# A change to a kernel

A Trainium2 kernel in raw Bass. Each change is traced through the code before it is run; then its result is given, and at the end why.

## The inputs

From the reference program:

~~~python
kernel_name = 'mk_flamingo_gated_d4_seqx_r8_96be85'
~~~

The reference program's inputs, by name, type and shape:

~~~text
x: float32 [4, 256, 256]
ctx_1024: float32 [4, 256, 128]
g_xattn: float32 [4]
g_ffn: float32 [4]
L0_xattn_Wq: float32 [128, 128]
L0_xattn_bq: float32 [128]
L0_xattn_Wk: float32 [128, 128]
L0_xattn_bk: float32 [128]
L0_ffn_gate_w: float32 [64, 256]
L0_ffn_w_gate: float32 [64, 256, 128]
L0_ffn_w_up: float32 [64, 256, 128]
L0_ffn_w_down: float32 [64, 128, 256]
L1_xattn_in_proj_w: float32 [256, 128]
L1_xattn_conv_w: float32 [256, 4]
L1_xattn_conv_b: float32 [256]
L1_xattn_x_proj_w: float32 [40, 256]
L1_xattn_dt_proj_w: float32 [256, 8]
L1_xattn_dt_proj_b: float32 [256]
L1_xattn_A_log: float32 [256, 16]
L1_xattn_D: float32 [256]
L1_ffn_A: float32 [64, 16, 256]
L1_ffn_B: float32 [64, 256, 16]
L1_ffn_W: float32 [256, 256]
L1_ffn_bias: float32 [256]
L2_xattn_Wq: float32 [256, 2048]
L2_xattn_Wk: float32 [128, 2048]
L2_xattn_Wv: float32 [128, 2048]
L2_xattn_Wo: float32 [2048, 256]
L2_xattn_gq: float32 [128]
L2_xattn_gk: float32 [128]
L2_ffn_Wr: float32 [8, 256]
L2_ffn_Wg: float32 [8, 176, 256]
L2_ffn_Wu: float32 [8, 176, 256]
L2_ffn_Wd: float32 [8, 256, 176]
L2_ffn_Wsg: float32 [352, 256]
L2_ffn_Wsu: float32 [352, 256]
L2_ffn_Wsd: float32 [256, 352]
L3_xattn_in_proj_w: float32 [256, 128]
L3_xattn_conv_w: float32 [256, 1, 4]
L3_xattn_conv_b: float32 [256]
L3_xattn_x_proj_w: float32 [40, 256]
L3_xattn_dt_proj_w: float32 [256, 8]
L3_xattn_dt_proj_b: float32 [256]
L3_xattn_A_log: float32 [256, 16]
L3_xattn_D: float32 [256]
L3_ffn_gate_w: float32 [32, 256]
L3_ffn_Wg: float32 [32, 256, 96]
L3_ffn_Wu: float32 [32, 256, 96]
L3_ffn_Wd: float32 [32, 96, 256]
L3_ffn_cWg: float32 [16, 256, 128]
L3_ffn_cWu: float32 [16, 256, 128]
L3_ffn_cWd: float32 [16, 128, 256]
~~~

## The kernel

This version passes the check below. Parts that the changes do not touch are left out, as marked.

~~~python
from contextlib import ExitStack
import concourse.bass as bass
from concourse import mybir
F32 = mybir.dt.float32
BF16 = mybir.dt.bfloat16
I32 = mybir.dt.int32
U32 = mybir.dt.uint32
ALU = mybir.AluOpType
ACT = mybir.ActivationFunctionType
AX_X = mybir.AxisListType.X
ds = bass.ds
P = 128
B, S, D = 4, 256, 256
C = 128
T = B * S
NT = T // P
HD = D // P
TPB = S // P
HALF = 512
# ... lines 20 to 22 left out
SSM_AT = 16800
ARENA = 32768
# ... lines 25 to 41 left out
def flamingo_kernel(nc, A, out):
    with ExitStack() as ctx:
        def sb(name, shape, dt=F32):
            return ctx.enter_context(nc.sbuf_tensor(name, shape, dt))
# ... lines 46 to 48 left out
        bank = [ctx.enter_context(nc.psum_tensor(f"bank{i}", [P, HALF], F32)) for i in range(8)]
# ... lines 50 to 53 left out
        ident = sb("ident", [P, P])
# ... lines 55 to 62 left out
        def area(at, *shape):
            n = 1
            for k in shape:
                n *= k
            assert at + n <= ARENA, (at, n)
            v = arena[:, at:at + n]
            if len(shape) == 2:
                v = v.rearrange("p (a b) -> p a b", a=shape[0])
            elif len(shape) == 3:
                v = v.rearrange("p (a b c) -> p a b c", a=shape[0], b=shape[1])
            return v
# ... lines 74 to 97 left out
        def prep_sp(sp):
# ... lines 99 to 105 left out
            sp.dma_start(gates[:, 0, :], A["g_xattn"].rearrange("(a n) -> a n", a=1).to_broadcast([P, LAYERS])).then_inc(s_ld_g, 16)
            sp.dma_start(gates[:, 1, :], A["g_ffn"].rearrange("(a n) -> a n", a=1).to_broadcast([P, LAYERS])).then_inc(s_ld_g, 16)
# ... lines 108 to 114 left out
        def prep_pe(pe, first, last_group):
            if first == 0:
                pe.wait_ge(s_const, 2)
            for n in range(first, last_group):
                blocks, dst = prep_groups[n]
                if n == 0:
                    pe.wait_ge(s_ld_ctx, 16)
# ... lines 122 to 128 stand in the diff
                at = 0
                for src in blocks:
                    rows = src.shape[0]
# ... lines 132 to 134 left out
        def prep_act(act, first, last_group):
            for n in range(first, last_group):
                blocks, dst = prep_groups[n]
                act.wait_ge(s_prep_t, n + 1)
                nc.scalar.copy(dst, bank[n % 2][0:dst.shape[0], 0:dst.shape[1]]).then_inc(s_prep, 1)
# ... lines 140 to 183 left out
        DI, DS, DR, DC = 256, 16, 8, 4
        HC = DI // P
        NB = 4
        GB = DS // NB
        GROUPS = B * GB * HC
        PAD = 4 + S
        bc_rows = nc.dram_tensor("bc_rows", [2, B, 2 * DS, S], F32, kind="Internal").ap()
        ssm_y = sb("ssm_y", [P, 2, B, HC, S])
        at = SSM_AT
# ... lines 193 to 202 left out
        at = ssm_tmp
# ... lines 204 to 221 left out
        s_ld_ssm = sem("s_ld_ssm")
# ... lines 223 to 240 left out
        s_ssm_sum = sem("s_ssm_sum")
# ... lines 242 to 248 stand in the diff
            ([dt_rows[:, m, c, :] for m in range(2) for c in range(HC)], dtT[:, :, :].rearrange("p a b -> p (a b)")),
        ]
        def ssm_loads_sp(sp):
            for m, name in enumerate(SSM):
# ... lines 253 to 260 left out
                    (ssm_A[:, m, :, :], A[name + "A_log"].rearrange("(c p) n -> p c n", p=P)),
# ... lines 262 to 269 stand in the diff
        def ssm_bank(i):
            return bank[4 + i]
        def ssm_in_pe(pe, m):
            if m:
                pe.wait_ge(s_ssm_y, B * HC)
                pe.wait_ge(s_f0_ye, PAIRS)
# ... lines 276 to 281 left out
        def ssm_in_act(act, m):
            if m:
                act.wait_ge(s_ssm_sum, GROUPS)
# ... lines 285 to 294 left out
        def ssm_in_dve(dve, m):
# ... lines 296 to 302 stand in the diff
            v = ssm_v[:, c, :].rearrange("p (b l) -> p b l", b=B)
# ... lines 304 to 327 left out
        def ssm_dt_act(act, m):
# ... lines 329 to 333 left out
            for c in range(HC):
                nc.scalar.activation(ssm_y[:, m, :, c, :], ssm_u[:, c, :].rearrange("p (b l) -> p b l", b=B), ACT.Copy,
                                     scale=ssm_par[:, 2, m, c:c + 1])
                for h in range(2):
                    cols = slice(h * HALF, (h + 1) * HALF)
                    act.wait_ge(s_sp_dtp, 4 * m + 2 * c + h + 1)
                    bias = ssm_par[:, 1, m, c:c + 1]
# ... lines 341 to 369 left out
        def ssm_load_sp(sp, m, b, g):
            n = m * B * GB + b * GB + g
            sp.wait_ge(s_ssm_in, HC * (n - 1))
            sp.wait_ge(s_ssm_hC, HC * (n - 1))
            if g == 0 and isinstance(b, int) and b == 0:
                sp.wait_ge(s_sp_bc, 16 * (m + 1))
                sp.wait_ge(s_sp_done, m + 1)
            for k in range(2):
                ssm_row_sp(sp, m, b, g, k)
# ... lines 379 to 395 left out
        def ssm_in_product(dve, m, b, j):
            g, c = j // HC, j % HC
            q = m * GROUPS + b * GB * HC + j
            turns = (m * B + b) * (GB // 2) + g // 2
            dve.wait_ge(s_ssm_B[g % 2], turns * 16 + 16)
            if not (isinstance(b, int) and m == 0 and b == 0 and j < 1):
                dve.wait_ge(s_ssm_h, q)
            nc.vector.tensor_tensor(ssm_in.rearrange("p (n l) -> p n l", n=NB),
                                    ssm_B[:, g % 2, :].rearrange("p (n l) -> p n l", n=NB),
                                    ssm_du[:, c, ds(b * S, S)].unsqueeze(1).to_broadcast([P, NB, S]),
                                    ALU.mult).then_inc(s_ssm_in, 1)
        def ssm_scan(dve, m, b, j):
            q = m * GROUPS + b * GB * HC + j
            dve.wait_ge(s_ssm_in, q + 1)
            dve.wait_ge(s_ssm_decay, q + 1)
            if not (isinstance(b, int) and m == 0 and b == 0 and j < 2):
                dve.wait_ge(s_ssm_hC, q - 1)
            nc.vector.tensor_tensor_scan(ssm_h[:, j % 2, :], ssm_decay[:, j % 2, :], ssm_in, 0.0,
                                         ALU.mult, ALU.add).then_inc(s_ssm_h, 1)
# ... lines 415 to 459 left out
        def ssm_out_dve(dve, m, b):
            for c in range(HC):
                dve.wait_ge(s_ssm_red, b * GB * HC + (GB - 1) * HC + c + 1)
                row = ssm_y[:, m, ds(b, 1), c, :].rearrange("p a l -> p (a l)")
                nc.vector.tensor_tensor(row, row, ssm_acc[:, c, :], ALU.add).then_inc(s_ssm_red_y, 1)
# ... lines 465 to 632 left out
        PAIRS = E0 // 2
        RING, WRING, TURN = 4, 8, 8
# ... lines 635 to 638 left out
        at = 0
# ... lines 640 to 689 left out
        s_f0_w = [sem(f"s_f0_w{r}") for r in range(WRING)]
# ... lines 691 to 716 left out
        share, spent, f0_work = sum(cost) / PAIRS, 0.0, [[] for n in range(PAIRS)]
# ... lines 718 to 916 left out
            def step(n, r, m):
                act.wait_ge(s_f0_T, n + 1)
                if n >= 2:
                    act.wait_ge(s_f0_gu, n - 1)
                nc.scalar.copy(f0_xgT[:, m, :], bank[m][:, :]).then_inc(s_f0_xgT, 1)
# ... lines 922 to 1048 left out
        l1_free = F0_W + NT * S
# ... lines 1050 to 1059 left out
        s_l1_ld = sem("s_l1_ld")
# ... lines 1061 to 1064 left out
        s_l1_mv = sem("s_l1_mv")
# ... lines 1066 to 1080 left out
        def turn_pe(pe, groups, banks, written, copied, loads={}):
            for n, (blocks, dst) in enumerate(groups):
                if n in loads:
                    (loaded, base), count = loads[n]
                    pe.wait_ge(loaded, base + count)
                if n >= 2:
                    pe.wait_ge(copied[0], copied[1] + n - 1)
                at = 0
                for src in blocks:
                    rows = src.shape[0]
                    last = nc.tensor.transpose(bank[banks[n % 2]][0:src.shape[1], at:at + rows], src, ident[0:rows, 0:rows])
                    at += rows
                last.then_inc(written[0], 1)
        def turn_act(act, groups, banks, written, copied):
            for n, (blocks, dst) in enumerate(groups):
                act.wait_ge(written[0], written[1] + n + 1)
                nc.scalar.copy(dst, bank[banks[n % 2]][0:dst.shape[0], 0:dst.shape[1]]).then_inc(copied[0], 1)
# ... lines 1098 to 1183 left out
            def add(i):
                dve.wait_ge(s_l1_out, i + 1)
                V.scalar_tensor_tensor(out=x[:, i, :], in0=bank[i % 2][:, 0:D], scalar=tanh_g[:, 1, 1:2], in1=x[:, i, :],
                                       op0=ALU.mult, op1=ALU.add).then_inc(s_l1_x, 1)
                norm_stats(dve, (i,), s_l1_x, i + 1)
# ... lines 1189 to 1210 left out
        H, HB = 16, 4
        L2_SCALE_EPS = EPS * P
        at = l1_free + 2 * AR + K1 * A1
# ... lines 1214 to 1244 left out
        s_x_wo_ld = sem("s_x_wo_ld")
        s_x_wk = [(s_f0_w[4 + r], 48 * PAIRS // WRING) for r in range(2)]
        s_x_vo = [(s_f0_w[6 + r], 48 * PAIRS // WRING) for r in range(2)]
        (s_x_K, s_x_Kc, s_x_ksq, s_x_kve, s_x_rk, s_x_khat, s_x_kt, s_x_kTc, s_x_q, s_x_qc, s_x_qsq, s_x_ss,
         s_x_qve, s_x_rq, s_x_S, s_x_top, s_x_max, s_x_exp, s_x_inv, s_x_M, s_x_Pt, s_x_PTc, s_x_O, s_x_Oc, s_x_wo,
         s_x_add) = (sem("s_x_" + n) for n in (
# ... lines 1251 to 1253 left out
        def after(eng, sem_, value):
            if not (isinstance(value, int) and value <= 0):
                if isinstance(sem_, tuple):
# ... lines 1257 to 1262 stand in the diff
            sp.dma_start(x_gqk[:, 0:1], A["L2_xattn_gq"].rearrange("(p a) -> p a", a=1)).then_inc(s_x_g, 16)
# ... lines 1264 to 1280 left out
            def head(i, k):
                h = i * HB + k
                if beyond(h + 2):
                    return
                sp.wait_ge(s_x_K, 2 * h + 2)
                load_k(h + 2, k % 2)
                sp.wait_ge(s_x_q, 2 * h + 2)
# ... lines 1288 to 1303 stand in the diff
                for p in range(2):
# ... lines 1305 to 1336 left out
            def keys_turn(g, r):
                pe.wait_ge(s_x_khat, g + 1)
                for n in range(2):
# ... lines 1340 to 1344 left out
                    for t in range(4):
                        last = nc.tensor.transpose(bank[n][:, t * P:(t + 1) * P], x_k[:, NT * r + 4 * n + t, :], ident[:, :])
                    last.then_inc(s_x_kt, 1)
            def piece(i, k, b):
# ... lines 1349 to 1354 stand in the diff
                    queries(h + 1, r, 1, turns)
                elif b == 1:
# ... lines 1357 to 1365 left out
            def scores(s, h, r, b):
                if b % 2 == 0:
                    pe.wait_ge(s_x_qc, 2 * h + b // 2 + 1)
                    pe.wait_ge(s_x_kTc, 2 * h + b // 2 + 1)
# ... lines 1370 to 1401 left out
            def step(i, k, b, ago=2):
                h = i * HB + k
                s = i * (HB * B) + (k * B + b)
                scores(s, h, k % 2, b)
                if ago >= 1:
                    turned(s - 1, (b - 1) % B)
                if ago >= 2:
                    back = b < 2
                    project_out(s - 2, h - back, (k - back) % 2, (b - 2) % B)
                piece(i, k, b)
                if ago >= 1:
                    mixed(s - 1, (b - 1) % B)
            pe.wait_ge(s_l1_mv, NT)
# ... lines 1415 to 1417 left out
# ... lines 1418 to 1433 stand in the diff
            mixed(end - 1, B - 1)
            project_out(end - 1, H - 1, (H - 1) % 2, B - 1)
        def x_act(act):
            def keys_copy(g, r, banks):
                for p in range(2):
                    act.wait_ge(s_x_K, 2 * g + p + 1)
                    after(act, s_x_kt, 2 * g - 2)
                    nc.scalar.copy(x_k[:, NT * r + 4 * p:NT * r + 4 * p + 4, :],
                                   bank[banks[p]][:, :].rearrange("p (t n) -> p t n", t=4)).then_inc(s_x_Kc, 1)
            def keys_squares(g, r, n):
                act.wait_ge(s_x_Kc, 2 * g + n + 1)
                after(act, s_x_kve, g)
                for t in range(4 * n, 4 * n + 4):
                    last = nc.scalar.activation(x_ksq[:, t, :], x_k[:, NT * r + t, :], ACT.Square,
                                                accum_out=x_kss[:, t:t + 1])
                last.then_inc(s_x_ksq, 1)
            def queries_copy(g, r, n):
                act.wait_ge(s_x_q, 2 * g + n + 1)
                after(act, s_x_S, 4 * g - (4 if n else 6))
                nc.scalar.copy(x_qT[:, r, n * HALF:(n + 1) * HALF], bank[2][:, :]).then_inc(s_x_qc, 1)
# ... lines 1454 to 1457 left out
            def wv_copy(g):
                after(act, s_x_vT, g + 1)
                after(act, s_x_M, g)
                nc.scalar.copy(x_wvT, bank[0][:, 0:P]).then_inc(s_x_vTc[0], 1)
# ... lines 1462 to 1466 left out
            def keys_turn_copy(g, r):
                if isinstance(g, int) and g == 0:
                    act.wait_ge(s_x_gqk, 1)
                for n in range(2):
                    act.wait_ge(s_x_kt, 2 * g + n + 1)
                    after(act, s_x_S, 4 * g - 4)
                    nc.scalar.activation(x_kT[:, r, n * HALF:(n + 1) * HALF], bank[n][:, :], ACT.Copy,
                                         scale=x_gqk[:, 0:1]).then_inc(s_x_kTc, 1)
            def piece(i, k, b):
# ... lines 1476 to 1481 stand in the diff
                    queries_copy(h + 1, r, 1)
                    if h >= 0 if isinstance(h, int) else True:
# ... lines 1484 to 1494 left out
            def turned_copy(s, b):
                act.wait_ge(s_x_Pt, s + 1)
                after(act, s_x_O, s - 1)
                nc.scalar.copy(x_PT[:, b % 2, :], bank[6][:, :]).then_inc(s_x_PTc, 1)
            def step(i, k, b, first=False):
# ... lines 1500 to 1504 left out
                for t in range(TPB):
                    last = nc.scalar.activation(x_P[:, b % 2, t * S:(t + 1) * S], bank[4 + b % 2][:, t * S:(t + 1) * S], ACT.Exp,
                                                bias=x_nb[:, b % 2, t:t + 1], scale=x_rq[:, k % 2, TPB * b + t:TPB * b + t + 1],
# ... lines 1508 to 1515 stand in the diff
            norm_act(act, 3)
# ... lines 1517 to 1532 stand in the diff
# ... lines 1533 to 1550 left out
            def add(s, b):
                dve.wait_ge(s_x_wo, s + 1)
                dve.wait_ge(s_x_inv, s + 1)
                after(dve, s_x_add, s)
                for t in range(TPB):
                    row = x[:, TPB * b + t, :]
                    last = V.scalar_tensor_tensor(out=row, in0=bank[3][:, t * D:(t + 1) * D], scalar=x_inv[:, b, t:t + 1], in1=row,
                                                  op0=ALU.mult, op1=ALU.add)
                last.then_inc(s_x_add, 1)
            def step(i, k, b, ago=2):
                h = i * HB + k
                s = i * (HB * B) + (k * B + b)
                par = b % 2
# ... lines 1564 to 1567 left out
                V.tensor_reduce(x_top[:, par, :], bank[4 + par][:, :].rearrange("p (t n) -> p t n", t=TPB), AX_X, ALU.max,
                                negate=True).then_inc(s_x_top, 1)
                dve.wait_ge(s_x_top, s + 1)
                for t in range(TPB):
                    last = V.tensor_scalar(x_nb[:, par, t:t + 1], x_top[:, par, t:t + 1],
                                           x_rq[:, k % 2, TPB * b + t:TPB * b + t + 1], None, ALU.mult)
# ... lines 1574 to 1605 stand in the diff
            inverse(end - 1, B - 1)
            add(end - 2, B - 2)
# ... lines 1608 to 1614 stand in the diff
# ... lines 1615 to 1625 left out
            def head(i, k, final=False):
# ... lines 1627 to 1666 stand in the diff
# ... lines 1667 to 1670 left out
        g_w = sb("g_w", [P, NT, E2])
        g_wT = ssm_y[0:E2, 0, :, :, :].rearrange(
            "p b c l -> p (b c l)")[:, 0:T]
# ... lines 1674 to 1709 stand in the diff
            while f < (e + 1) * F2:
# ... lines 1711 to 1809 stand in the diff
                last = V.max(g_best[:, i, :], g_p[:, i, :])
# ... lines 1811 to 1815 left out
            for i in range(NT):
                last = V.tensor_tensor(g_eq[:, i, :, :], iota_e[:, 0:E2].unsqueeze(1).to_broadcast([P, K2, E2]),
                                       g_idxf[:, i, 0:K2].unsqueeze(2).to_broadcast([P, K2, E2]), ALU.is_equal)
            dve_link(last)
# ... lines 1820 to 1852 stand in the diff
        TILES = T * K3 // P + E3
        assert TILES == E0 and F3S == P
        at = 0
        e_w = arena[:, at:at + E3 * HD * 2 * F3].rearrange(
            "p (e h n) -> p e h n", e=E3, h=HD); at += E3 * HD * 2 * F3
        e_cw = arena[:, at:at + E3S * HD * 2 * F3S].rearrange("p (e h n) -> p e h n", e=E3S, h=HD); at += E3S * HD * 2 * F3S
        e_wd = area(at, E3, D); at += E3 * D
        e_cwd = area(at, E3S, D); at += E3S * D
# ... lines 1861 to 1904 left out
        s_e_xg = [(s, 2 * 16 * PAIRS // RING) for s in s_f0_xg] + [(sem(f"s_e_xg{r}"), 0) for r in range(4, XR)]
        s_e_T, s_e_xgT, s_e_gu, s_e_sg, s_e_mul, s_e_Ht, s_e_d, s_e_ye = (
            (s, PAIRS) for s in (s_f0_T, s_f0_xgT, s_f0_gu, s_f0_sg, s_f0_h, s_f0_act, s_f0_d, s_f0_ye))
        s_e_hTc = (s_x_O, H * B)
        s_e_st = [(sem(f"s_e_st{r}"), 0) for r in range(4)]
# ... lines 1910 to 1925 stand in the diff
# ... lines 1926 to 2042 left out
            def step(t, k, turns):
                if k == 0:
                    read.clear()
                if not (static(t) and t + 1 >= TILES):
                    turn(t + 1, (k + 1) % XR, turns + (k + 1) // XR)
                if not (static(t) and t >= TILES):
                    gate_up(t, k % 4, k)
                if not (static(t) and not 0 <= t - 1 < TILES):
                    h_turn(t - 1, (k - 1) % 4)
                if not (static(t) and t < 2):
                    down(t - 2, (k - 2) % 4, k - 2)
# ... lines 2054 to 2088 left out
            def step(t, k, turns):
                if not (static(t) and t + 1 >= TILES):
                    xgT_copy(t + 1, (k + 1) % 4)
                if not (static(t) and t >= TILES):
                    silu(t, k % 4)
                if not (static(t) and not 0 <= t - 1 < TILES):
                    hT_copy(t - 1, (k - 1) % 4)
# ... lines 2096 to 2186 left out
            def step(t, k, turns):
                if not (static(t) and t >= TILES):
                    mult(t, k % 4)
                if not (static(t) and t < 2):
                    evict(t - 2, (k - 2) % 4, turns * (XR // 4) + (k - 2) // 4)
# ... lines 2192 to 2204 left out
        dve_link, pool_link, act_link = Link(nc.vector, s_dve), Link(nc.gpsimd, s_pool), Link(nc.scalar, s_act)
# ... lines 2206 to 2216 left out
        def _(pool):
# ... lines 2218 to 2224 left out
            l1_pool(pool)
# ... lines 2226 to 2231 stand in the diff
        def _(act):
# ... lines 2233 to 2272 left out
def kernel(**inputs):
# ... lines 2274 to 2284 left out
    for i, (shape, dtype) in enumerate(_OUTS):
        dt = _mybir.dt.from_np(_np.dtype(dtype))
        outs.append(nc.dram_tensor(f"out_{i}_dram", shape, dt, kind="ExternalOutput").ap())
# ... lines 2288 to 2290 left out
~~~

## The check

Each version is built for the chip and then run in the instruction-level simulator with its race detector on. The run must end, and the outputs must be finite and agree with the reference within bounds. A version can fail by a data race, a semaphore race, a deadlock, NaN or inf, wrong values, a read of memory that it has not written, or a refusal by the build. The simulator fills memory that was never written with NaN and refuses most reads of bytes that still belong to an earlier tile.

## Change 1, to the kernel above

~~~diff
--- before.py
+++ after.py
@@ -122,7 +122,7 @@
                 if n == 2:
                     pe.wait_ge(s_ld_w0, 16 * N_W0)
                 if n == 4:
-                    pe.wait_ge(s_ld_ssm, 16 * 16)
+                    pe.wait_ge(s_ld_ssm, 16 * 18)
                     pe.wait_ge(s_yT, NT // 2)
                 if n >= 2:
                     pe.wait_ge(s_prep, n - 1)
@@ -242,7 +242,13 @@
         s_ssm_y = sem("s_ssm_y")
         s_ssm_red = sem("s_ssm_red")
         s_ssm_red_y = sem("s_ssm_red_y")
+        g_wr = sb("g_wr", [8, D])
+        e_gw = sb("e_gw", [32, D])
+        g_wrT = sb("g_wrT", [P, HD, 8])
+        e_gwT = sb("e_gwT", [P, HD, 32])
         prep_groups += [
+            ([g_wr[:, h * P:(h + 1) * P] for h in range(HD)], g_wrT[:, :, :].rearrange("p h e -> p (h e)")),
+            ([e_gw[:, h * P:(h + 1) * P] for h in range(HD)], e_gwT[:, :, :].rearrange("p h e -> p (h e)")),
             ([win_rows[:, m, c, :] for m in range(2) for c in range(HC)], winT[:, :, :].rearrange("p a b -> p (a b)")),
             ([xp_rows[:, m, c * P:(c + 1) * P] for m in range(2) for c in range(HC)],
              xpT[:, :, :].rearrange("p a b -> p (a b)")),
@@ -262,8 +268,10 @@
                 ]
                 for dst, src in loads:
                     sp.dma_start(dst, src).then_inc(s_ld_ssm, 16)
+            sp.dma_start(g_wr[:, :], A["L2_ffn_Wr"]).then_inc(s_ld_ssm, 16)
+            sp.dma_start(e_gw[:, :], A["L3_ffn_gate_w"]).then_inc(s_ld_ssm, 16)
         def ssm_A_act(act):
-            act.wait_ge(s_ld_ssm, 16 * 16)
+            act.wait_ge(s_ld_ssm, 16 * 18)
             flat = ssm_A[:, :, :, :].rearrange("p m c n -> p (m c n)")
             act_link(nc.scalar.activation(flat, flat, ACT.Exp))
             nc.scalar.mul(flat, flat, -1.0).then_inc(s_A, 1)
@@ -296,7 +304,7 @@
             if m:
                 dve.wait_ge(s_ssm_sum, GROUPS)
             else:
-                dve.wait_ge(s_ld_ssm, 16 * 16)
+                dve.wait_ge(s_ld_ssm, 16 * 18)
             dve_link(nc.vector.memset(ssm_pad[:, :, 0:DC - 1], 0.0))
         def ssm_conv_dve(dve, m, c, taps):
             dve.wait_ge(s_sp_pad, 4 * m + 2 * c + 2)
@@ -1257,6 +1265,8 @@
                     eng.wait_ge(sem_[0], sem_[1] + value)
                 else:
                     eng.wait_ge(sem_, value)
+        def x_group(h):
+            return divmod(h, GB * HC)
         def beyond(g):
             return isinstance(g, int) and g >= H
         def x_sp(sp):
@@ -1288,16 +1298,13 @@
                 load_q(h + 2, k % 2)
                 sp.wait_ge(s_x_M, h + 1)
                 load_vo(h + 2, k % 2)
-            for k in range(HB):
-                ssm_load_sp(sp, 1, 0, k)
-                head(0, k)
-            with sp.Fori(1, H // HB - 1) as i:
-                for k in range(HB):
-                    ssm_load_sp(sp, 1, i, k)
-                    head(i, k)
-            for k in range(HB):
-                ssm_load_sp(sp, 1, B - 1, k)
-                head(H // HB - 1, k)
+            for g in range(3):
+                g_load_sp(sp, g)
+            for h in range(H):
+                if h % HC == 0:
+                    b, j = x_group(h)
+                    ssm_load_sp(sp, 1, b, j // HC)
+                head(h // HB, h % HB)
         def x_pe(pe):
             def keys(g, r, banks, turns):
                 after(pe, s_x_wk[r], turns * 16 + 16)
@@ -1349,6 +1356,10 @@
                 h = i * HB + k
                 r, turns = (k + 1) % 2, i * (HB // 2) + (k + 1) // 2
                 if beyond(h + 1):
+                    if b == 0:
+                        pe.wait_ge(s_x_kTc, 2 * H)
+                    if b < 3:
+                        g_turn_pe(pe, b, (0, 1))
                     return
                 if b == 0:
                     wv_turn(h + 1, r, turns)
@@ -1418,16 +1429,9 @@
             queries(0, 0, 0, 0)
             for b in range(B):
                 piece(0, -1, b)
-            for k in range(HB):
+            for h in range(H):
                 for b in range(B):
-                    step(0, k, b, ago=k * B + b)
-            with pe.Fori(1, H // HB - 1) as i:
-                for k in range(HB):
-                    for b in range(B):
-                        step(i, k, b)
-            for k in range(HB):
-                for b in range(B):
-                    step(H // HB - 1, k, b)
+                    step(h // HB, h % HB, b, ago=min(h * B + b, 2))
             end = H * B
             turned(end - 1, B - 1)
             project_out(end - 2, H - 1, (H - 1) % 2, B - 2)
@@ -1476,6 +1480,8 @@
                 h = i * HB + k
                 r = (k + 1) % 2
                 if beyond(h + 1):
+                    if b < 3:
+                        g_turn_act(act, b, (0, 1))
                     return
                 if b == 0:
                     wv_copy(h + 1)
@@ -1508,8 +1514,8 @@
                                                 accum_out=x_sum[:, b, t:t + 1])
                 last.then_inc(s_x_exp, 1)
                 piece(i, k, b)
-                if b % 2 == 0:
-                    ssm_act(act, 1, i, 2 * k + b // 2)
+                if b == 1:
+                    ssm_act(act, 1, *x_group(i * HB + k))
             keys_copy(0, 0, (4, 5))
             keys_squares(0, 0, 0)
             keys_squares(0, 0, 1)
@@ -1517,16 +1523,9 @@
             queries_copy(0, 0, 0)
             for b in range(B):
                 piece(0, -1, b)
-            for k in range(HB):
+            for h in range(H):
                 for b in range(B):
-                    step(0, k, b, first=(k == 0 and b == 0))
-            with act.Fori(1, H // HB - 1) as i:
-                for k in range(HB):
-                    for b in range(B):
-                        step(i, k, b)
-            for k in range(HB):
-                for b in range(B):
-                    step(H // HB - 1, k, b)
+                    step(h // HB, h % HB, b, first=(h == 0 and b == 0))
             turned_copy(H * B - 1, B - 1)
         def x_dve(dve):
             V = nc.vector
@@ -1574,32 +1573,25 @@
                 last.then_inc(s_x_max, 1)
                 if ago >= 1:
                     inverse(s - 1, (b - 1) % B)
-                if par:
-                    ssm_scan(dve, 1, i, 2 * k + b // 2)
-                else:
-                    ssm_in_product(dve, 1, i, 2 * k + b // 2)
+                if b == 2:
+                    ssm_in_product(dve, 1, *x_group(h))
+                elif b == 3:
+                    ssm_scan(dve, 1, *x_group(h))
                 if ago >= 2:
                     add(s - 2, (b - 2) % B)
                 if b == 1 and not beyond(h + 1):
                     krms(h + 1)
                 if b == 2 and not beyond(h + 1):
                     qrms(h + 1)
-                if b == 1 and k == 0 and not (isinstance(i, int) and i == 0):
-                    ssm_out_dve(dve, 1, i - 1)
+                if b == 1 and h and x_group(h)[1] == 0:
+                    ssm_out_dve(dve, 1, x_group(h)[0] - 1)
                 if ago >= 1:
                     mixed_copy(s - 1, (b - 1) % B)
             krms(0)
             qrms(0)
-            for k in range(HB):
+            for h in range(H):
                 for b in range(B):
-                    step(0, k, b, ago=k * B + b)
-            with dve.Fori(1, H // HB - 1) as i:
-                for k in range(HB):
-                    for b in range(B):
-                        step(i, k, b)
-            for k in range(HB):
-                for b in range(B):
-                    step(H // HB - 1, k, b)
+                    step(h // HB, h % HB, b, ago=min(h * B + b, 2))
             end = H * B
             norm_stats(dve, range(0, TPB), s_x_add, end - 3)
             norm_stats(dve, range(TPB, 2 * TPB), s_x_add, end - 2)
@@ -1608,7 +1600,6 @@
             norm_stats(dve, range(2 * TPB, 3 * TPB), s_x_add, end - 1)
             mixed_copy(end - 1, B - 1)
             add(end - 1, B - 1)
-            ssm_out_dve(dve, 1, B - 1)
             norm_stats(dve, range(3 * TPB, 4 * TPB), s_x_add, end)
         def x_pool(pool):
             def krms(g, r):
@@ -1627,40 +1618,24 @@
                 h = i * HB + k
                 if not final:
                     krms(h + 1, (k + 1) % 2)
-                ssm_out_pool(pool, 1, i, 2 * k)
-                if not final:
                     qrms(h + 1, (k + 1) % 2)
-                ssm_out_pool(pool, 1, i, 2 * k + 1)
+                ssm_out_pool(pool, 1, *x_group(h))
             krms(0, 0)
             qrms(0, 0)
-            for k in range(HB):
-                head(0, k)
-            with pool.Fori(1, H // HB - 1) as i:
-                for k in range(HB):
-                    head(i, k)
-            for k in range(HB):
-                head(H // HB - 1, k, final=(k == HB - 1))
+            for h in range(H):
+                head(h // HB, h % HB, final=(h == H - 1))
         E2, F2, FS2, K2 = 8, 176, 352, 2
         RC = E2 * F2 // P
         g_rows = [P] * RC + [min(P, FS2 - i * P) for i in range(-(-FS2 // P))]
         GC = len(g_rows)
-        at = 0
-        g_gT = area(at, GC * D); at += GC * D
-        g_uT = area(at, GC * D); at += GC * D
-        g_dT = area(at, GC, D); at += GC * D
-        g_wbc = area(at, RC, T); at += RC * T
-        g_raw = ARENA - (2 * GC * D + HD * (E2 * F2 + FS2))
-        assert at <= g_raw and SSM_AT <= g_raw
-        g_raw_g = area(g_raw, GC, D)
-        g_raw_u = area(g_raw + GC * D, GC, D)
-        g_raw_d = area(g_raw + 2 * GC * D, HD, E2 * F2 + FS2)
-        g_sg = area(g_raw, 2, HALF)
-        g_m = area(g_raw + 2 * HALF, HALF)
-        g_hT = area(g_raw + 3 * HALF, 4, HALF)
-        g_wr = sb("g_wr", [E2, D])
-        e_gw = sb("e_gw", [32, D])
-        e_gwT = sb("e_gwT", [P, HD, 32])
-        g_wrT = sb("g_wrT", [P, HD, E2])
+        g_T = area(0, 3, 3 * D)
+        g_raw = area(l1_free, 3, 3 * D)
+        at = l1_free + 3 * 3 * D
+        g_wbc = area(at, 3, T); at += 3 * T
+        g_sg = area(at, 2, HALF); at += 2 * HALF
+        g_m = area(at, HALF); at += HALF
+        g_hT = area(at, 4, HALF); at += 4 * HALF
+        assert 3 * 3 * D <= 3 * NT * P and at <= SSM_AT
         g_p = sb("g_p", [P, NT, E2])
         g_top = sb("g_top", [P, NT])
         g_sum = sb("g_sum", [P, NT])
@@ -1674,36 +1649,22 @@
         w_rows = nc.dram_tensor("w_rows", [E2, T], F32, kind="Internal").ap()
         def wait(eng, signal, value):
             eng.wait_ge(signal[0], signal[1] + value)
-        s_g_ld = (s_l1_ld, 16 * 6)
         s_g_pt = (s_l1_pt, len(l1_groups))
         s_g_prep = (s_l1_prep, len(l1_groups))
         s_g_logit = (s_l1_vec, NT)
+        s_g_exp = (s_l1_mv, NT)
         s_g_top = (s_l1_sq, NT)
-        s_g_exp = (s_l1_mv, NT)
         s_g_w = (s_l1_v, NT)
         s_g_wt = (s_l1_Pt, NT)
         s_g_wT = (s_l1_PT, NT)
         s_g_rows = (s_x_g, 48)
-        s_g_bc = (s_x_wo_ld, 0)
-        s_g_bc0 = (s_f0_w[3], 48 * PAIRS // WRING)
-        FEW = 2
         s_g_gu = (s_l1_P, NT)
         s_g_sg = (s_x_ksq, 2 * H)
         s_g_h = (s_x_Kc, 2 * H)
         s_g_d = (s_l1_out, NT)
         s_g_x = (s_l1_x, NT)
-        s_g_ldg, s_g_ldu, s_g_ldd = ((s_f0_w[r], 48 * PAIRS // WRING) for r in range(3))
-        g_groups = [([g_wr[:, h * P:(h + 1) * P] for h in range(HD)], g_wrT[:, :, :].rearrange("p h e -> p (h e)"))]
-        g_groups.append(([e_gw[:, h * P:(h + 1) * P] for h in range(HD)], e_gwT[:, :, :].rearrange("p h e -> p (h e)")))
-        for raw, dst in ((g_raw_g, g_gT), (g_raw_u, g_uT)):
-            for c in range(0, GC, 2):
-                cols = sum(HD * g_rows[k] for k in (c, c + 1))
-                g_groups.append(([raw[0:g_rows[k], k, h * P:(h + 1) * P] for k in (c, c + 1) for h in range(HD)],
-                                 dst[:, c * D:c * D + cols]))
-        for cs in [(c, c + 1) for c in range(0, GC - 2, 2)] + [(GC - 2,), (GC - 1,)]:
-            rows = g_rows[cs[0]]
-            g_groups.append(([g_raw_d[:, jh, c * P:c * P + rows] for c in cs for jh in range(HD)],
-                             g_dT[0:rows, cs[0]:cs[-1] + 1, :].rearrange("p c n -> p (c n)")))
+        s_g_raw = [(s_f0_w[r], 48 * PAIRS // WRING) for r in range(3)]
+        s_g_bc = [(s_f0_w[3], 48 * PAIRS // WRING), (s_x_wo_ld, 0), (s_f0_w[4], 48 * PAIRS // WRING + 16 * H // 2)]
         g_spans = []
         for e in range(E2):
             f = e * F2
@@ -1711,99 +1672,179 @@
                 stop = min((f // P + 1) * P, (e + 1) * F2)
                 g_spans.append((f // P, f % P, stop - f // P * P, e))
                 f = stop
+        SH = GC - RC
+        g_order = list(range(RC, GC)) + list(range(RC))
+        g_steps = [(n, k) for n in range(2) for k in range(SH)] + [(n, k) for k in range(SH, GC) for n in range(2)]
+        STEPS = 2 * GC
+        def g_spans_of(c):
+            return [s[1:] for s in g_spans if s[0] == c]
+        def g_raw_count(k):
+            return sum(2 + max(1, len(g_spans_of(g_order[j]))) for j in range(k % 3, k + 1, 3))
+        def g_bc_count(m):
+            return sum(len(g_spans_of(j)) for j in range(m % 3, m + 1, 3))
+        def g_turn_at(k):
+            return k + 1 if k < 6 else 2 * k - 4
+        def g_load_sp(sp, k):
+            c, r = g_order[k], k % 3
+            rows, loaded = g_rows[c], s_g_raw[r][0]
+            raw = g_raw[:, r, :]
+            for w, kind in enumerate("gu"):
+                if c < RC:
+                    src = A["L2_ffn_W" + kind].rearrange("e f d -> (e f) d")[c * P:(c + 1) * P, :]
+                else:
+                    src = A["L2_ffn_Ws" + kind][(c - RC) * P:(c - RC) * P + rows, :]
+                sp.dma_start(raw[0:rows, w * D:(w + 1) * D], src).then_inc(loaded, 16)
+            raw_d = raw[:, 2 * D:3 * D].rearrange("p (h f) -> p h f", h=HD)
+            if c >= RC:
+                src = A["L2_ffn_Wsd"].rearrange("(h p) f -> p h f", p=P)[:, :, (c - RC) * P:(c - RC) * P + rows]
+                sp.dma_start(raw_d[:, :, 0:rows], src).then_inc(loaded, 16)
+            for p0, p1, e in g_spans_of(c):
+                f0 = c * P + p0 - e * F2
+                src = A["L2_ffn_Wd"].rearrange("e (h p) f -> p h e f", p=P)[:, :, e, f0:f0 + p1 - p0]
+                sp.dma_start(raw_d[:, :, p0:p1], src).then_inc(loaded, 16)
+        def g_turn_pe(pe, k, banks):
+            r, rows = k % 3, g_rows[g_order[k]]
+            wait(pe, s_g_raw[r], 16 * g_raw_count(k))
+            if k:
+                wait(pe, s_g_prep, k)
+            for j in range(4):
+                nc.tensor.transpose(bank[banks[0]][:, j * rows:(j + 1) * rows],
+                                    g_raw[0:rows, r, j * P:(j + 1) * P], ident[0:rows, 0:rows])
+            for j in range(HD):
+                last = nc.tensor.transpose(bank[banks[1]][0:rows, j * P:(j + 1) * P],
+                                           g_raw[:, r, 2 * D + j * P:2 * D + j * P + rows], ident[:, :])
+            last.then_inc(s_g_pt[0], 1)
+        def g_turn_act(act, k, banks):
+            r, rows = k % 3, g_rows[g_order[k]]
+            wait(act, s_g_pt, k + 1)
+            nc.scalar.copy(g_T[:, r, 0:4 * rows], bank[banks[0]][:, 0:4 * rows])
+            nc.scalar.copy(g_T[0:rows, r, 2 * D:3 * D], bank[banks[1]][0:rows, 0:D]).then_inc(s_g_prep[0], 1)
+        XG = H
+        g_work = [[] for t in range(STEPS)]
+        pending = [(what, q) for q in range(XG, GROUPS) for what in ("product", "scan")]
+        for t in range(1, STEPS):
+            share = 2 if t < 2 * SH else (2, 1, 1)[(t - 2 * SH) % 3]
+            g_work[t], pending = pending[:share], pending[share:]
+        assert not pending
+        g_last = max(t for t in range(STEPS) if g_work[t])
+        def g_group(q):
+            return divmod(q, GB * HC)
         def g_sp(sp):
-            sp.wait_ge(s_ssm_red_y, B * HC)
-            pad = FS2 // P * P
-            sp.dma_start(g_wr[:, :], A["L2_ffn_Wr"]).then_inc(s_g_ld[0], 16)
-            sp.dma_start(e_gw[:, :], A["L3_ffn_gate_w"]).then_inc(s_g_ld[0], 16)
-            for dst, name, shared, loaded in ((g_raw_g, "Wg", "Wsg", s_g_ldg), (g_raw_u, "Wu", "Wsu", s_g_ldu)):
-                sp.dma_start(dst[:, 0:RC, :], A["L2_ffn_" + name].rearrange("e f d -> (e f) d").rearrange(
-                    "(c p) d -> p c d", p=P)).then_inc(loaded[0], 16)
-                sp.dma_start(dst[:, RC:GC - 1, :], A["L2_ffn_" + shared][0:pad, :].rearrange("(c p) d -> p c d", p=P)
-                             ).then_inc(loaded[0], 16)
-                sp.dma_start(dst[0:FS2 - pad, GC - 1, :], A["L2_ffn_" + shared][pad:FS2, :]).then_inc(loaded[0], 16)
-            for jh in range(HD):
-                sp.dma_start(g_raw_d[:, jh, 0:E2 * F2].rearrange("p (e f) -> p e f", e=E2),
-                             A["L2_ffn_Wd"].rearrange("e (h p) f -> p h e f", p=P)[:, jh, :, :]).then_inc(s_g_ldd[0], 16)
-            sp.dma_start(g_raw_d[:, :, E2 * F2:], A["L2_ffn_Wsd"].rearrange("(h p) f -> p h f", p=P)).then_inc(s_g_ldd[0], 16)
+            for k in range(3, 6):
+                wait(sp, s_g_pt, k - 2)
+                g_load_sp(sp, k)
+            scans = [q for t in range(STEPS) for what, q in g_work[t] if what == "product" and q % HC == 0]
+            at = {q: t for t in range(STEPS) for what, q in g_work[t] if what == "product"}
+            def scan_loads(t):
+                while scans and at[scans[0]] <= t + 3:
+                    b, j = g_group(scans.pop(0))
+                    ssm_load_sp(sp, 1, b, j // HC)
+            scan_loads(0)
             wait(sp, s_g_wT, 2)
             sp.dma_start(w_rows, g_wT[:, :]).then_inc(s_g_rows[0], 16)
             wait(sp, s_g_rows, 16)
-            for c, p0, p1, e in g_spans:
-                sp.dma_start(g_wbc[p0:p1, c, :], w_rows[e:e + 1, :].to_broadcast([p1 - p0, T])
-                             ).then_inc((s_g_bc0 if c < FEW else s_g_bc)[0], 16)
-        g_steps = [(n, c) for n in range(2) for c in list(range(RC, GC)) + list(range(RC))]
+            def rows_load(m):
+                r = m % 3
+                for p0, p1, e in g_spans_of(m):
+                    sp.dma_start(g_wbc[p0:p1, r, :], w_rows[e:e + 1, :].to_broadcast([p1 - p0, T])
+                                 ).then_inc(s_g_bc[r][0], 16)
+            for m in range(3):
+                rows_load(m)
+            for t in range(SH, STEPS):
+                for k in range(6, GC):
+                    if g_turn_at(k - 3) == t:
+                        wait(sp, s_g_pt, k - 2)
+                        g_load_sp(sp, k)
+                m, odd = divmod(t - 2 * SH - 2, 2)
+                if m >= 0 and not odd and m + 3 < RC:
+                    wait(sp, s_g_h, 2 * SH + 2 * m + 2)
+                    rows_load(m + 3)
+                scan_loads(t)
+                if t == g_last + 1:
+                    e_early_sp(sp)
         def g_pe(pe):
-            turn_pe(pe, g_groups, (4, 5), s_g_pt, s_g_prep,
-                    {0: (s_g_ld, 16 * 2), 2: (s_g_ldg, 16 * 3), 2 + GC // 2: (s_g_ldu, 16 * 3), 2 + GC: (s_g_ldd, 16 * 3)})
+            wait(pe, s_g_prep, 3)
             norm_pe(pe, 5, 4)
             pe.wait_ge(s_yT, 5 * NT // 2)
-            wait(pe, s_g_prep, len(g_groups))
             for i in range(NT):
                 for h in range(HD):
                     last = nc.tensor.matmul(bank[6][:, i * E2:(i + 1) * E2], yT[:, h, i * P:(i + 1) * P], g_wrT[:, h, :],
                                             start=(h == 0), stop=(h == HD - 1))
             last.then_inc(s_g_logit[0], 1)
             def gate_up(t):
-                n, c = g_steps[t]
-                rows = g_rows[c]
+                n, k = g_steps[t]
+                rows = g_rows[g_order[k]]
+                wait(pe, s_g_prep, max(k + 1, *(j + 1 for j in range(GC) if j < SH or g_turn_at(j) <= t - 2)))
                 if t >= 2:
                     wait(pe, s_g_h, t - 1)
-                for w, wt in enumerate((g_gT, g_uT)):
+                for w in range(2):
                     for h in range(HD):
-                        last = nc.tensor.matmul(bank[2 * (t % 2) + w][0:rows, :], wt[:, c * D + h * rows:c * D + (h + 1) * rows],
+                        at = (2 * w + h) * rows
+                        last = nc.tensor.matmul(bank[2 * (t % 2) + w][0:rows, :], g_T[:, k % 3, at:at + rows],
                                                 yT[:, h, n * HALF:(n + 1) * HALF], start=(h == 0), stop=(h == HD - 1))
                 last.then_inc(s_g_gu[0], 1)
             def down(t):
-                n, c = g_steps[t]
-                rows = g_rows[c]
+                n, k = g_steps[t]
+                rows = g_rows[g_order[k]]
                 wait(pe, s_g_h, t + 1)
                 for i in range(NT // 2):
                     last = nc.tensor.matmul(bank[4 + 2 * n + i // 2][:, i % 2 * D:(i % 2 + 1) * D],
-                                            g_hT[0:rows, t % 4, i * P:(i + 1) * P], g_dT[0:rows, c, :],
-                                            start=(t % GC == 0 and i % 2 == 0), stop=(t % GC == GC - 1),
+                                            g_hT[0:rows, t % 4, i * P:(i + 1) * P], g_T[0:rows, k % 3, 2 * D:3 * D],
+                                            start=(k == 0 and i % 2 == 0), stop=(k == GC - 1),
                                             skip_group_check=True)
                 last.then_inc(s_g_d[0], 1)
             gate_up(0)
-            wait(pe, s_g_w, 1)
-            for q in range(2):
-                for i in range(4):
-                    last = nc.tensor.transpose(bank[6 + q][0:E2, i * P:(i + 1) * P], g_w[:, 4 * q + i, :], ident[:, :])
-            last.then_inc(s_g_wt[0], 1)
-            gate_up(1)
-            for t in range(2 * GC):
-                if t == GC:
+            for t in range(STEPS):
+                if t + 1 < STEPS:
+                    gate_up(t + 1)
+                for k in range(SH, GC):
+                    if g_turn_at(k) == t:
+                        wait(pe, s_g_h, t + 1)
+                        g_turn_pe(pe, k, (2 * (t % 2), 2 * (t % 2) + 1))
+                if t == SH:
                     wait(pe, s_g_wT, 2)
-                if t + 1 < 2 * GC and t:
-                    gate_up(t + 1)
                 down(t)
+                if t == SH - 1:
+                    wait(pe, s_g_w, 1)
+                    for q in range(2):
+                        for i in range(4):
+                            last = nc.tensor.transpose(bank[6 + q][0:E2, i * P:(i + 1) * P], g_w[:, 4 * q + i, :], ident[:, :])
+                    last.then_inc(s_g_wt[0], 1)
         def g_act(act):
-            act.wait_ge(s_x_add, H * B)
-            turn_act(act, g_groups, (4, 5), s_g_pt, s_g_prep)
             norm_act(act, 4)
             wait(act, s_g_top, 1)
-            for i in range(NT):
-                last = nc.scalar.activation(g_p[:, i, :], bank[6][:, i * E2:(i + 1) * E2], ACT.Exp,
-                                            bias=g_top[:, i:i + 1], accum_out=g_sum[:, i:i + 1])
-            last.then_inc(s_g_exp[0], 1)
-            for t in range(2 * GC):
-                if t == 1:
-                    wait(act, s_g_wt, 1)
-                    for q in range(2):
-                        nc.scalar.copy(g_wT[:, q * HALF:(q + 1) * HALF], bank[6 + q][0:E2, :]).then_inc(s_g_wT[0], 1)
-                rows = g_rows[g_steps[t][1]]
+            nc.scalar.activation(g_p[:, :, :], g_p[:, :, :], ACT.Exp).then_inc(s_g_exp[0], 1)
+            for t in range(STEPS):
+                rows = g_rows[g_order[g_steps[t][1]]]
                 wait(act, s_g_gu, t + 1)
                 if t >= 2:
                     wait(act, s_g_h, t - 1)
                 nc.scalar.activation(g_sg[0:rows, t % 2, :], bank[2 * (t % 2)][0:rows, :], ACT.Silu).then_inc(s_g_sg[0], 1)
+                for k in range(SH, GC):
+                    if g_turn_at(k) == t - 1:
+                        g_turn_act(act, k, (2 * ((t - 1) % 2), 2 * ((t - 1) % 2) + 1))
+                if t == SH:
+                    wait(act, s_g_wt, 1)
+                    for q in range(2):
+                        nc.scalar.copy(g_wT[:, q * HALF:(q + 1) * HALF], bank[6 + q][0:E2, :]).then_inc(s_g_wT[0], 1)
+                for what, q in (g_work[t + 1] if t + 1 < STEPS else []):
+                    if what == "product":
+                        ssm_act(act, 1, *g_group(q))
+        def g_pool(pool):
+            for q in range(XG, GROUPS):
+                ssm_out_pool(pool, 1, *g_group(q))
         def g_dve(dve):
             V = nc.vector
             dve.wait_ge(s_x_add, H * B)
             norm_dve(dve, 5)
             wait(dve, s_g_logit, 1)
-            V.tensor_reduce(g_top[:, :], bank[6][:, 0:NT * E2].rearrange("p (i e) -> p i e", i=NT), AX_X, ALU.max,
-                            negate=True).then_inc(s_g_top[0], 1)
+            logits = bank[6][:, 0:NT * E2].rearrange("p (i e) -> p i e", i=NT)
+            dve_link(V.tensor_reduce(g_top[:, :], logits, AX_X, ALU.max))
+            V.tensor_tensor(g_p[:, :, :], logits, g_top[:, :].unsqueeze(2).to_broadcast([P, NT, E2]),
+                            ALU.subtract).then_inc(s_g_top[0], 1)
+            ssm_out_dve(dve, 1, g_group(XG)[0] - 1)
             wait(dve, s_g_exp, 1)
+            dve_link(V.tensor_reduce(g_sum[:, :], g_p[:, :, :], AX_X, ALU.add))
             dve_link(V.reciprocal(g_sum[:, :], g_sum[:, :]))
             dve_link(V.tensor_tensor(g_p[:, :, :], g_p[:, :, :], g_sum[:, :].unsqueeze(2).to_broadcast([P, NT, E2]), ALU.mult))
             for i in range(NT):
@@ -1820,33 +1861,40 @@
             dve_link(V.tensor_tensor(g_w[:, :, :], g_eq[:, :, 0, :], g_eq[:, :, 1, :], ALU.add))
             V.tensor_tensor(g_w[:, :, :], g_w[:, :, :], g_p[:, :, :], ALU.mult).then_inc(s_g_w[0], 1)
             def add(n):
-                wait(dve, s_g_d, GC * (n + 1))
+                wait(dve, s_g_d, STEPS - 1 + n)
                 for i in range(2):
                     rows = x[:, 4 * n + 2 * i:4 * n + 2 * i + 2, :].rearrange("p a n -> p (a n)")
                     V.scalar_tensor_tensor(out=rows, in0=bank[4 + 2 * n + i][:, :], scalar=tanh_g[:, 1, 2:3], in1=rows,
                                            op0=ALU.mult, op1=ALU.add).then_inc(s_g_x[0], 1)
                 norm_stats(dve, range(4 * n, 4 * n + 4), s_g_x[0], s_g_x[1] + 2 * n + 2)
-            for t in range(2 * GC):
-                n, c = g_steps[t]
-                rows = g_rows[c]
+            for t in range(STEPS):
+                n, k = g_steps[t]
+                rows = g_rows[g_order[k]]
                 wait(dve, s_g_sg, t + 1)
                 if t >= 4:
                     wait(dve, s_g_d, t - 3)
                 if t:
                     wait(dve, s_g_h, t)
                 h = g_hT[0:rows, t % 4, :]
-                if c >= RC:
+                if k < SH:
                     V.tensor_tensor(h, g_sg[0:rows, t % 2, :], bank[2 * (t % 2) + 1][0:rows, :], ALU.mult).then_inc(s_g_h[0], 1)
                 else:
-                    few = len([s for s in g_spans if s[0] < FEW])
-                    if t == GC - RC:
-                        wait(dve, s_g_bc0, 16 * few)
-                    if t == GC - RC + FEW:
-                        wait(dve, s_g_bc, 16 * (len(g_spans) - few))
+                    m = k - SH
+                    if n == 0:
+                        wait(dve, s_g_bc[m % 3], 16 * g_bc_count(m))
                     dve_link(V.tensor_tensor(g_m, g_sg[:, t % 2, :], bank[2 * (t % 2) + 1][:, :], ALU.mult))
-                    V.tensor_tensor(h, g_m, g_wbc[:, c, n * HALF:(n + 1) * HALF], ALU.mult).then_inc(s_g_h[0], 1)
-                if t == GC:
-                    add(0)
+                    V.tensor_tensor(h, g_m, g_wbc[:, m % 3, n * HALF:(n + 1) * HALF], ALU.mult).then_inc(s_g_h[0], 1)
+                for what, q in g_work[t]:
+                    if what == "product":
+                        ssm_in_product(dve, 1, *g_group(q))
+                    else:
+                        ssm_scan(dve, 1, *g_group(q))
+                    b, j = g_group(q)
+                    if what == "scan" and j == HC - 1 and b > g_group(XG)[0]:
+                        ssm_out_dve(dve, 1, b - 1)
+                if t == g_last + 2:
+                    ssm_out_dve(dve, 1, B - 1)
+            add(0)
             add(1)
         E3, F3, K3, GROUP3 = 32, 96, 4, 2
         E3S, F3S, SMALL = E3 // GROUP3, 128, 0.05
@@ -1910,16 +1958,22 @@
         s_e_ld = (s_x_w[0], 16 * H // 2)
         s_e_more = [(s, 16 * SUMS) for s in s_f0_more]
         s_e_x = (s_f0_x, B)
-        EL = 10
+        EL = 14
+        E_EARLY = -(-(SSM_AT - E3 * HD * 2 * F3) // (HD * 2 * F3S))
+        def e_load_sp(sp, dst, n, name, first, last):
+            for w, kind in enumerate("gu"):
+                src = A["L3_ffn_" + name + kind].rearrange("e (h p) i -> p h e i", p=P)
+                for h in range(HD):
+                    sp.dma_start(dst[:, first:last, h, w * n:(w + 1) * n], src[:, h, first:last, :]).then_inc(s_e_ld[0], 16)
+        def e_early_sp(sp):
+            sp.wait_ge(s_ssm_red_y, B * HC)
+            sp.dma_start(e_wd[0:F3, :, :], A["L3_ffn_Wd"].rearrange("e i n -> i e n")).then_inc(s_e_ld[0], 16)
+            sp.dma_start(e_cwd, A["L3_ffn_cWd"].rearrange("e i n -> i e n")).then_inc(s_e_ld[0], 16)
+            e_load_sp(sp, e_cw, F3S, "cW", E_EARLY, E3S)
         def e_sp(sp):
             wait(sp, s_g_x, 4)
-            for dst, n, name in ((e_w, F3, "W"), (e_cw, F3S, "cW")):
-                for w, kind in enumerate("gu"):
-                    src = A["L3_ffn_" + name + kind].rearrange("e (h p) i -> p h e i", p=P)
-                    for h in range(HD):
-                        sp.dma_start(dst[:, :, h, w * n:(w + 1) * n], src[:, h, :, :]).then_inc(s_e_ld[0], 16)
-            sp.dma_start(e_wd[0:F3, :, :], A["L3_ffn_Wd"].rearrange("e i n -> i e n")).then_inc(s_e_ld[0], 16)
-            sp.dma_start(e_cwd, A["L3_ffn_cWd"].rearrange("e i n -> i e n")).then_inc(s_e_ld[0], 16)
+            e_load_sp(sp, e_w, F3, "W", 0, E3)
+            e_load_sp(sp, e_cw, F3S, "cW", 0, E_EARLY)
             sp.wait_ge(s_z_x, 2 * B)
             sp.dma_start(e_sums[0][0:T, :].rearrange("(i p) d -> p i d", p=P), x[:, :, :]).then_inc(s_e_init[0], 16)
             sp.wait_ge(s_y, 8 * NT)
@@ -2226,6 +2280,7 @@
             norm_pool(pool, 4)
             x_pool(pool)
             norm_pool(pool, 5)
+            g_pool(pool)
             norm_pool(pool, 6)
             e_pool(pool)
         @block.scalar
~~~

### Trace

1. The hunks, in order:
   - `prep_pe`, `ssm_A_act` and `ssm_in_dve`: waits on `s_ld_ssm` go from 16*16 to 16*18.
   - `g_wr`, `e_gw`, `g_wrT`, `e_gwT`: allocated earlier. Two groups go in front of the SSM `prep_groups`, and two DMAs feed them.
   - `x_*`: loops unrolled over 16 heads. One SSM group runs per head instead of two. The last head transposes g pieces 0 to 2 through banks 0 and 1.
   - g area: `g_T` at arena 0, `g_raw` at `l1_free`, then `g_wbc`, `g_sg`, `g_m`, `g_hT`. New semaphore bases.
   - `g_sp`, `g_pe`, `g_act`, `g_pool`, `g_dve`: streamed weights in three slots, SSM groups 16 to 31 interleaved, softmax rewritten.
   - `e_*`: part of the expert loads becomes early, and `EL` goes from 10 to 14.

2. Prep. Are the new rows written before PE reads them? Both DMAs increment `s_ld_ssm`, and `if n == 4` waits 18*16, all 18 transfers. `g_wr` is 8 x 256, so two [8,128] transposes fill 16 columns, the width of `g_wrT`. `e_gw` fills 64. The ACT copy uses `dst.shape`. Waits on `s_prep` with fixed numbers, or other uses of `s_ld_ssm`, would stand in left-out lines.

3. The constants. RC = 8*176/128 = 11. Shared rows are 128, 128, 96, so GC = 14, SH = 3, STEPS = 28. `g_steps` is (0,0),(0,1),(0,2),(1,0),(1,1),(1,2), then t = 2k + n for k from 3 to 13. `g_turn_at` gives 4, 5, 6 for k = 3, 4, 5, then 8, 10 up to 22.

4. Does a turned piece overwrite a `g_T` slot still in use? k=3 replaces k=0, used at t = 0 and 3; it is turned in PE step 4, after `down(3)` was issued. k=4 replaces k=1 (t = 1, 4), turned at 5. k=5 replaces k=2 (t = 2, 5), turned at 6. k=13 replaces k=10 (t = 20, 21), turned at 22. ACT writes after `s_g_pt`, raised by a later PE transpose; the Trainium skill's TensorE page states that matmuls start and end in program order. This closes.

5. PSUM of the turns. A turn at t uses banks 2*(t%2) and the next one. It first waits `s_g_h >= t+1`, so DVE and ACT have finished with them. The next writer, `gate_up(t+2)`, waits for every j with `g_turn_at(j) <= t`. At t=6 that is j=3, value 4, equal to k+1. At t=10 it is j=6, value 7, more than k+1 = 6. No bank overlap.

6. Can those waits form a cycle? In PE step 5, `gate_up(6)` wants the copy of k=3. ACT makes it in step 5, after `silu(5)`, which needs `gate_up(5)` from PE step 4. The transpose of k=3 in step 4 needs h(4), which needs `silu(4)`. All are earlier. The gate: after `down(2)` PE waits `s_g_w`, which DVE raises before its loop. ACT copies it at t=3, and PE waits `s_g_wT` 2 before `down(3)` opens banks 6 and 7. No cycle.

7. Raw loads. A routed c issues 2 + len(spans) DMAs, a shared c 3; `g_raw_count` adds the same. Loads k>=3 wait `s_g_pt k-2`, so slot k%3 has been read and the earlier count consumed. Shapes: `raw_d` is [128,2,128]. The transposes read 4 pieces of [rows,128] and two of [128,rows], all loaded; outputs are at most 512 columns, one bank.

8. SSM schedule. t = 1 to 5 take two items each (groups 16 to 20); then 2,1,1 repeats from t=6, 22 items, ending at t=21. So `g_last` is 21. `ssm_act` for q runs in ACT step t-1; scan q-2 always lies at DVE step t-2 or earlier. Loads: q=18 has n=25 and waits `s_ssm_in >= 48`, all 16 products of x. q=20 (t=5) is loaded in SP step 3, waiting 50, products of t=1 and 2. q=30 (t=19) is loaded at step 16 and waits 60, products through t=15. No load waits on a later product.

9. Accumulator turnover: b=0 is added at h=8, b=1 in `g_dve`, b=2 after scan 25, b=3 at t=23. Scan 25 waits local `s_ssm_hC` 24, meaning groups 0 to 23, so Pool need not pass the turnover first. It closes on the printed waits; the body of `ssm_out_pool` is left out.

10. Row ring. `rows_load(m+3)` waits `s_g_h >= 2*3 + 2m + 2`, both halves of m. `s_g_bc[2]` starts at 48*PAIRS//WRING + 128; x loads eight even heads on that semaphore at 16 each, as `turns * 16 + 16` implies. The counts agree.

11. Early expert loads. `E_EARLY` = ceil((16800-12288)/512) = 9, so the first early float is 12288 + 4608 = 16896, above `SSM_AT`. The end is 20480 + 8192 + 4096 = 32768, exactly `ARENA`. SP waits `s_ssm_red_y` 8, raised at DVE t=23, and no later g load follows in SP. DMAs: 2 + 4 + 4 + 4 = 14 = `EL`. The rest waits `s_g_x` 4.

12. Softmax. DVE subtracts the maximum with one PSUM input, legal, then ACT exponentiates after `s_g_top`, and the sum waits `s_g_exp`. `add(0)` waits `s_g_d` 27, that is `down(26)`, the last of n=0; `add(1)` waits 28. Start flags fall on t=0 and t=3 only.

13. Last head: is `g_T` at arena 0..2303 still in use? The assert bounds it by 3*NT*P = 3072, consistent with `x_k` (2*NT*P) plus `x_ksq`. PE waits `s_x_kTc >= 2*H`, after which keys are only read through `x_kT`. Their addresses are left out. Banks 0 and 1 hold keys and their turns, copied by then.

14. `g_load_sp` 0 to 2 writes `l1_free`..+2304 early in `x_sp`. Might layer 1 still read those bytes, or `x_*` begin inside them? `x_*` begins at `l1_free + 2 * AR + K1 * A1`; the size and any wait stand in left-out lines 1264 to 1280. The printed lines show no overlap, but no closing line either.

15. Weighing: printed counts, rings and loops all close. The riskiest new access is the early `g_raw` load, left open by hidden lines; of the visible ones it is the `g_T` rewrite, closed by the PE step order and ACT's wait on `s_g_pt`. The forecast is a pass, with a data race at `l1_free` as the likeliest alternative.

Verdict before the run: it passes the check (chance of passing: 70 in 100).

### Result

The version passed the check. It also gave the right result on a Trainium2 chip.

## Why change 1 passed

A near version failed with a data race:

~~~text
PsumBankConflict: PSUM bank conflict (core 0): PE WRITE(bank1) and the earlier Activation READ(bank1) both use PSUM bank 1, partitions 0-31, and nothing orders them: the earlier instruction is Activation instruction #1008 and engine PE is only synchronized with Activation instructions through #1007.
Prior Instruction I-4268 : ACT Activation wait:S[s_x_S]>=56 out=[dt.float32@arena_set+10624:[[32768, 128], [1, 512]]] in=[dt.float32@bank1_set:[[512, 128], [1, 512]], 0, dt.float32@x_gqk_set:[[2, 128], [1, 1]], 0] func=ActivationFunctionType.Copy  update:S[s_x_kTc]++1
[cut]
~~~

From that version to this one:

~~~diff
--- before.py
+++ after.py
@@ -1357,4 +1357,6 @@
                 r, turns = (k + 1) % 2, i * (HB // 2) + (k + 1) // 2
                 if beyond(h + 1):
+                    if b == 0:
+                        pe.wait_ge(s_x_kTc, 2 * H)
                     if b < 3:
                         g_turn_pe(pe, b, (0, 1))
@@ -1735,5 +1737,5 @@
             at = {q: t for t in range(STEPS) for what, q in g_work[t] if what == "product"}
             def scan_loads(t):
-                while scans and at[scans[0]] <= t + 4:
+                while scans and at[scans[0]] <= t + 3:
                     b, j = g_group(scans.pop(0))
                     ssm_load_sp(sp, 1, b, j // HC)
@@ -1750,13 +1752,13 @@
                 rows_load(m)
             for t in range(SH, STEPS):
-                scan_loads(t)
                 for k in range(6, GC):
                     if g_turn_at(k - 3) == t:
                         wait(sp, s_g_pt, k - 2)
                         g_load_sp(sp, k)
-                m, odd = divmod(t - 2 * SH - 2 * 3, 2)
+                m, odd = divmod(t - 2 * SH - 2, 2)
                 if m >= 0 and not odd and m + 3 < RC:
                     wait(sp, s_g_h, 2 * SH + 2 * m + 2)
                     rows_load(m + 3)
+                scan_loads(t)
                 if t == g_last + 1:
                     e_early_sp(sp)
~~~

The tightest new place is the last head. With h = 15, `beyond(h + 1)` is true, so PE calls `g_turn_pe(pe, b, (0, 1))` and transposes weight pieces into banks 0 and 1. ACT's `keys_turn_copy` for g = 15 reads `bank[n]` for n = 0 and 1, and each copy raises `s_x_kTc`; the last value is 2*15 + 2 = 32 = 2*H.

At b = 0, `scores` waits only `2 * h + b // 2 + 1` = 31, which covers the bank 0 copy. The wait for 32 comes at b = 2, after the first piece has been written. The added `pe.wait_ge(s_x_kTc, 2 * H)` closes this.

The near version lacked that line. Its message names the pair: a PE write of bank1 against ACT #1008, whose `S[s_x_S]>=56` is 4*15 - 4 and which updates `s_x_kTc`. PE was synchronized only through #1007, consistent with the wait for 31.

The rule comes from the message and the Trainium skill's PSUM page: two engines on one bank and quadrant need an order. Later pieces are ordered by `wait(pe, s_g_prep, k)`. The chip run of this version was right; the near version on a chip is not run.

The trace in hindsight. One detail of step 14 is false: the size cannot stand in left-out lines 1264 to 1280, because `AR`, `K1` and `A1` are already used above them in `at = l1_free + 2 * AR + K1 * A1`; only a wait could stand there. Step 13 decided the tight place: it cites the wait `s_x_kTc >= 2*H` and says banks 0 and 1 were "copied by then". It did not set the 31 of `scores` beside the 32, and step 15 named the `g_T` rewrite and the `g_raw` load as riskiest instead. Steps 2, 9, 10, 13 and 14 rested partly on left-out lines. The result settles the doubt of step 14 on `l1_free` for the simulated run: no race was reported there, and the chip's output was right.

To carry over. When a last loop trip reuses PSUM banks for new work, compare the value each existing wait reaches at that point with the count of the last reader of every reused bank; a wait that covers the first bank's copy may leave the second open.
